# A change to a kernel

A Trainium2 kernel in raw Bass. Each change is traced through the code before it is run; then its result is given, and at the end why.

## The inputs

From the reference program:

~~~python
kernel_name = 'mk_macaron_d1_jaxref_r8_e16eb8'
_drawn_inputs = setup_inputs
def setup_inputs(seed: int=0):
    np.random.seed(seed)
    _w = jnp.asarray
    def _L0_attn_setup():
        import jax, jax.numpy as jnp
        import numpy as np
        B, S, E, H, G = (2, 256, 256, 16, 4)
        D = E // H
        key = jax.random.key(seed)
        ks = jax.random.split(key, 7)
        scale = 1.0 / np.sqrt(E)
        x = jax.random.normal(ks[0], (B, S, E), dtype=jnp.float32)
        Wq = jax.random.normal(ks[1], (H, E, D), dtype=jnp.float32) * scale
        bq = jax.random.normal(ks[2], (H, D), dtype=jnp.float32) * 0.02
        Wk = jax.random.normal(ks[3], (G, E, D), dtype=jnp.float32) * scale
        bk = jax.random.normal(ks[4], (G, D), dtype=jnp.float32) * 0.02
        Wv = jax.random.normal(ks[5], (G, E, D), dtype=jnp.float32) * scale
        bv = jax.random.normal(ks[6], (G, D), dtype=jnp.float32) * 0.02
        return {'x': x, 'Wq': Wq, 'bq': bq, 'Wk': Wk, 'bk': bk, 'Wv': Wv, 'bv': bv}
    _L0_attn_in = _L0_attn_setup()
    def _L0_ffn_setup():
        import jax, jax.numpy as jnp
        import numpy as np
        D_MODEL = 256
        D_EXPERT = 1024
        EPS = 1e-08
        def ternary_quant(w):
            scale = jnp.mean(jnp.abs(w)) + EPS
            q = jnp.clip(jnp.round(w / scale), -1.0, 1.0) * scale
            return w + jax.lax.stop_gradient(q - w)
        key = jax.random.key(seed)
        k_x, k_up, k_gate, k_down = jax.random.split(key, 4)
        std_in = 1.0 / np.sqrt(D_MODEL)
        std_exp = 1.0 / np.sqrt(D_EXPERT)
        return {'x': jax.random.normal(k_x, (4, 256, D_MODEL), dtype=jnp.float32), 'W_up': jax.random.normal(k_up, (D_EXPERT, D_MODEL), dtype=jnp.float32) * std_in, 'W_gate': jax.random.normal(k_gate, (D_EXPERT, D_MODEL), dtype=jnp.float32) * std_in, 'W_down': jax.random.normal(k_down, (D_MODEL, D_EXPERT), dtype=jnp.float32) * std_exp}
    _L0_ffn_in = _L0_ffn_setup()
    _d = {'L0_attn_x': _L0_attn_in['x'], 'L0_attn_Wq': _L0_attn_in['Wq'], 'L0_attn_bq': _L0_attn_in['bq'], 'L0_attn_Wk': _L0_attn_in['Wk'], 'L0_attn_bk': _L0_attn_in['bk'], 'L0_attn_Wv': _L0_attn_in['Wv'], 'L0_attn_bv': _L0_attn_in['bv'], 'L0_ffn_W_up': _L0_ffn_in['W_up'], 'L0_ffn_W_gate': _L0_ffn_in['W_gate'], 'L0_ffn_W_down': _L0_ffn_in['W_down']}
    _x0 = _d['L0_attn_x']
    _d['L0_attn_x'] = jax.random.normal(jax.random.fold_in(jax.random.key(seed), 1), (16, 256, 256), dtype=_x0.dtype)
    del _x0
    return _d
def setup_inputs(seed=0):
    import zlib
    import numpy as np
    out = dict(_drawn_inputs(seed))
    spreads = {}
    factors = {'L0_attn_bq': 8.0, 'L0_attn_bk': 8.0}
    for name, (base, spread) in spreads.items():
        noise = np.random.default_rng([zlib.crc32(name.encode()), seed]).standard_normal(out[name].shape)
        drawn = base * np.exp(spread * noise) if base else spread * noise
        out[name] = jnp.asarray(drawn.astype(out[name].dtype))
    for name, factor in factors.items():
        out[name] = (out[name] * factor).astype(out[name].dtype)
    return out
~~~

## The kernel

This version passes the check below. Parts that the changes do not touch are left out, as marked.

~~~python
from contextlib import ExitStack
import concourse.bass as bass
from concourse import mybir
P = 128
ALU = mybir.AluOpType
ACT = mybir.ActivationFunctionType
AXX = mybir.AxisListType.X
F32 = mybir.dt.float32
F16 = mybir.dt.float16
U32 = mybir.dt.uint32
I32 = mybir.dt.int32
RMAX = bass.bass_isa.ReduceOp.max
# ... lines 13 to 16 left out
MAX_UNIT = 4096.0
EXPONENT_BITS = 0x7F800000
RSQRT_GUESS = 0x5F3759DF
RSTD_STEPS = 12
def macaron_block(nc, x_in, Wq, bq, Wk, bk, Wv, bv, W_up, W_gate, W_down, out):
    NB, S, D = x_in.shape
    H, _, DH = Wq.shape
    G = Wk.shape[0]
    HPG = H // G
# ... lines 26 to 28 left out
    TC = 512
    TT = TC // P
    NC = NB * S // TC
    BC = TC // S
    QT = S // P
    NT = NC * TT
    HH = H // 2
    VW = 32
# ... lines 37 to 41 left out
    with ExitStack() as ctx:
        def sb(name, shape, dt=F32):
            return ctx.enter_context(nc.sbuf_tensor(name, shape, dt))
        def sem(name):
            return ctx.enter_context(nc.semaphore(name))
# ... lines 47 to 65 left out
        bq_col = sb("bq_col", [P, 2])
# ... lines 67 to 73 left out
        mv = sb("mv", [P, TT, 2])
        var = sb("var", [P, TT])
        rstd = sb("rstd", [P, TT])
        newton = sb("newton", [P, 2, TT])
        xn = sb("xn", [P, TT, D])
# ... lines 79 to 87 left out
        q_hi = sb("q_hi", [P, 2, TC], F16)
        q_lo = sb("q_lo", [P, 2, TC], F16)
# ... lines 90 to 92 left out
        q_st = sb("q_st", [P, 2, H, TC], F16)
        k_st = sb("k_st", [P, 2, G, TC], F16)
        k_mx = sb("k_mx", [P, 2, G, TC], F16)
        val = sb("val", [P, 2, TT, G, VW])
        rowmax = sb("rowmax", [P, 2, QT, H])
        sm_out = sb("sm_out", [P, 2, P + S], F16)
        mx_hi = sb("mx_hi", [HH, 2, S], F16)
        mx_32 = sb("mx_32", [HH, 2, S])
        mx_lo = sb("mx_lo", [HH, 2, S], F16)
        o_rec = sb("o_rec", [P, 2, H])
        o_norm = sb("o_norm", [P, 2, D])
        bank = [ctx.enter_context(nc.psum_tensor(f"bank{i}", [P, 512], F32)) for i in range(8)]
# ... lines 105 to 110 stand in the diff
        const_ready = sem("const_ready")
        pool_self = sem("pool_self")
        abs_ready = sem("abs_ready")
        wsum_ready = sem("wsum_ready")
        dve_self = sem("dve_self")
        tern_ready = sem("tern_ready")
        wtr_ready = sem("wtr_ready")
        wT_ready = sem("wT_ready")
        most_ready = sem("most_ready")
        bound_ready = sem("bound_ready")
        attn_w_ready = sem("attn_w_ready")
        ln_stats, ln_mv, ln_rstd = sem("ln_stats"), sem("ln_mv"), sem("ln_rstd")
        xn_ready = sem("xn_ready")
        tr_ready = sem("tr_ready")
        xh_ready, xl_ready = sem("xh_ready"), sem("xl_ready")
        u_ready, g_ready = sem("u_ready"), sem("g_ready")
        silu_ready, hid_ready = sem("silu_ready"), sem("hid_ready")
        hh_ready, hl_ready = sem("hh_ready"), sem("hl_ready")
        acc_ready, res_done = sem("acc_ready"), sem("res_done")
        xT_ready = sem("xT_ready")
        qkv_ready = sem("qkv_ready")
        qkv_hi, qkv_lo = sem("qkv_hi"), sem("qkv_lo")
        vT_ready, vtr_ready, val_ready = sem("vT_ready"), sem("vtr_ready"), sem("val_ready")
        scr_written = sem("scr_written")
        st_loaded = [sem(f"st_loaded{n}") for n in range(2)]
        sm_ready, sm_done = sem("sm_ready"), sem("sm_done")
        mxT_ready, mx_ready, mxlo_ready = sem("mxT_ready"), sem("mx_ready"), sem("mxlo_ready")
        mx_loaded = [sem(f"mx_loaded{n}") for n in range(2)]
        st_ready, exp_done, prob_ready = sem("st_ready"), sem("exp_done"), sem("prob_ready")
        pv_ready, oT_ready = sem("pv_ready"), sem("oT_ready")
        otr_ready, rec_ready, onorm_ready = sem("otr_ready"), sem("rec_ready"), sem("onorm_ready")
        xadd_done = sem("xadd_done")
        out_done = sem("out_done")
        dve_passed, pe_passed, pool_passed = sem("dve_passed"), sem("pe_passed"), sem("pool_passed")
        N_SCR, N_ST = 4, 12
# ... lines 146 to 148 left out
        def _(sp):
# ... lines 150 to 171 left out
            def write_scratch(c, par):
                sp.wait_ge(qkv_lo, 3 * c + 3)
                for part, k_part, q_part in ((0, k_hi, q_hi), (1, k_lo, q_lo)):
                    sp.dma_start(k_scr[par, part].rearrange("g d t -> (g d) t"),
                                 k_part[G * DH:P, :]).then_inc(scr_written, 16)
                    sp.dma_start(q_scr[par, part].rearrange("(m h) d t -> (h d) m t", m=2),
                                 q_part[:, :, :]).then_inc(scr_written, 16)
            def read_scratch(c, par):
                sp.wait_ge(scr_written, 16 * N_SCR * (c + 1))
                for n, (q_part, k_part) in enumerate(((0, 0), (1, 0), (0, 1), (1, 1))):
                    rows = slice(n * DH, (n + 1) * DH)
                    for dst, scr, part in ((k_mx, k_scr, k_part), (k_st, k_scr, k_part), (q_st, q_scr, q_part)):
                        sp.dma_start(dst[rows, par, :, :],
                                     scr[par, part].rearrange("h d t -> d h t")).then_inc(st_loaded[par], 16)
            def load_max(b, k, half):
                par, seq = k // 2 % 2, k % 2
                sp.wait_ge(mxlo_ready, 2 * b + half + 1)
                heads, cols = slice(half * HH, (half + 1) * HH), slice(seq * S, (seq + 1) * S)
                sp.dma_start(q_st[64:65, par, heads, cols], mx_hi[:, half, :]).then_inc(mx_loaded[half], 16)
                sp.dma_start(q_st[65:66, par, heads, cols], mx_lo[:, half, :]).then_inc(mx_loaded[half], 16)
            def attention_pair(pair, last):
                c0 = 2 * pair
                for k in range(4):
# ... lines 195 to 205 stand in the diff
            write_scratch(0, 0)
            read_scratch(0, 0)
            write_scratch(1, 1)
            read_scratch(1, 1)
            load_max(0, 0, 0)
            load_max(0, 0, 1)
            with sp.Fori(0, NC // 2 - 1) as i:
                attention_pair(i, False)
            attention_pair(NC // 2 - 1, True)
            for c in range(NC):
                sp.wait_ge(res_done, 2 + NT + TT * (c + 1))
                sp.dma_start(out_dram[:, TT * c:TT * (c + 1), :],
                             x[:, TT * c:TT * (c + 1), :]).then_inc(out_done, 16)
            sp.wait_ge(out_done, 16 * NC)
        @block.gpsimd
        def _(pool):
# ... lines 222 to 243 left out
            pool.memset(o_norm[:, :, :], 0.0).then_inc(xadd_done, 2)
            pool.wait_ge(xadd_done, 2)
            pool.wait_ge(most_ready, 1)
            pool.partition_all_reduce(qk_bound[:, :], qk_most[:, :], P, RMAX).then_inc(bound_ready, 1)
            def causal(n, par):
                pool.wait_ge(exp_done, 3 * n + 3)
                pool.sem_inc(pool_passed)
                early = prob[:, par, 0:2, :].rearrange("p i (h q) -> p (i h) q", q=S)[:, :, 0:P]
                late = prob[:, par, 2, :].rearrange("p (h q) -> p h q", q=P)
                pool.affine_select(out=early, in_=early, compare_op=ALU.is_ge, fill=0.0, base=0,
                                   pattern=[[0, HPG], [1, P]], channel_multiplier=-1)
                pool.affine_select(out=late, in_=late, compare_op=ALU.is_ge, fill=0.0, base=0,
                                   pattern=[[0, HPG], [1, P]], channel_multiplier=-1).then_inc(prob_ready, 1)
            def max_rest(b, half):
                pool.wait_ge(mx_ready, 2 * b + half + 1)
                if not isinstance(b, int) or b > 0:
                    pool.wait_ge(mx_loaded[half], 32 * b)
                pool.tensor_tensor(mx_lo[:, half, :], mx_32[:, half, :], mx_hi[:, half, :],
                                   ALU.subtract).then_inc(mxlo_ready, 1)
# ... lines 263 to 282 stand in the diff
        @block.scalar
        def _(act):
            def abs_sum(m):
                act.wait_ge(ld_w[m], 16)
                if m:
                    act.wait_ge(abs_ready, m)
                act.activation(w_abs, w_raw[:, m, :], ACT.Abs, accum_out=w_sum[:, m:m + 1]).then_inc(abs_ready, 1)
            def copy_weights(m):
                dst = (wT_up[:, :, :], wT_gate[:, :, :],
                       wT_down[:, :, :].rearrange("p (a n) d -> p a (n d)", a=2))[m]
                for t in range(2):
                    act.wait_ge(wtr_ready, 2 * m + t + 1)
                    act.activation(dst[:, t, :], bank16[2 * m + t], ACT.Copy).then_inc(wT_ready, 1)
            def x_high(n, q, par):
                for d in range(ND):
                    act.wait_ge(tr_ready, 2 * q + d + 1)
                    act.activation(xh[:, par, d, :], TR[d][:, :], ACT.Copy).then_inc(xh_ready, 1)
            def feed_forward(ph):
                def chunk(c, par, nxt):
                    for e in range(NE):
# ... lines 303 to 306 left out
                        act.activation(silu[:, e % 2, :], U[e % 2][:, :], ACT.Silu,
                                       scale=w_scale[:, 0:1]).then_inc(silu_ready, 1)
# ... lines 309 to 322 left out
                chunk(NC - 1, 1, False)
            def xT_copy(c):
                for d in range(ND):
                    act.wait_ge(tr_ready, 2 * (NC + c) + d + 1)
                    act.activation(xT[:, d, :], MI[d][:, :], ACT.Copy).then_inc(xT_ready, 1)
            def project_high(c):
                act.wait_ge(qkv_ready, 3 * c + 1)
                act.activation(vT[:, :], MI[0][0:G * DH, :], ACT.Identity, bias=bkv_col[0:G * DH, :]).then_inc(vT_ready, 1)
                if not (isinstance(c, int) and c == 0):
# ... lines 332 to 341 stand in the diff
                               MI[1][:, 0:TT * G * DH].rearrange("p (t g d) -> p t g d", t=TT, g=G),
                               ACT.Copy).then_inc(val_ready, 1)
            def max_copy(b, half):
# ... lines 345 to 352 stand in the diff
                    act.wait_ge(st_ready, 3 * n + i + 1)
                    act.activation(prob[:, par, i, :], ST[i][:, :], ACT.Exp,
                                   scale=qk_scale[:, 4:5]).then_inc(exp_done, 1)
            def attention_pair(pair, last):
                c0 = 2 * pair
                for k in range(4):
                    b, odd = 2 * c0 + k, k % 2
                    c, par = c0 + k // 2, k // 2
                    for g in range(G):
# ... lines 362 to 390 stand in the diff
            abs_sum(0)
            abs_sum(1)
            copy_weights(0)
            feed_forward(0)
            attention()
            feed_forward(1)
        @block.vector
        def _(dve):
            steps = [0]
            def step(ins):
                steps[0] += 1
                ins.then_inc(dve_self, 1)
                dve.wait_ge(dve_self, steps[0])
            def scale_of(m):
# ... lines 405 to 407 left out
                dve.tensor_scalar(w_thr[:, m, 0:1], w_scale[:, m:m + 1], 0.5, None, ALU.mult)
                step(dve.tensor_scalar(w_thr[:, m, 1:2], w_scale[:, m:m + 1], -0.5, None, ALU.mult))
            def ternary(m):
                if m:
                    dve.wait_ge(wtr_ready, 2 * m)
                step(dve.tensor_scalar(w_neg, w_raw[:, m, :], w_thr[:, m, 1:2], None, ALU.is_lt))
                dve.scalar_tensor_tensor(out=w_tern[:, :], in0=w_raw[:, m, :], scalar=w_thr[:, m, 0:1],
                                         in1=w_neg, op0=ALU.is_gt, op1=ALU.subtract).then_inc(tern_ready, 1)
            def ln_1(q, t0):
                for t in range(TT):
                    ins = dve.bn_stats(stats[:, t, :], x[:, t0 + t, :])
# ... lines 419 to 424 stand in the diff
                ins.then_inc(ln_mv, 1)
            def ln_3(q):
                dve.wait_ge(ln_mv, q + 1)
                dve.tensor_scalar(var[:, :], mv[:, :, 1], LN_EPS, None, ALU.add).then_inc(ln_rstd, 1)
                dve.wait_ge(ln_rstd, RSTD_STEPS * q + 1)
                dve.tensor_scalar(rstd[:, :].bitcast(U32), var[:, :].bitcast(U32), 1, None,
                                  ALU.logical_shift_right).then_inc(ln_rstd, 1)
                dve.wait_ge(ln_rstd, RSTD_STEPS * q + 2)
                dve.tensor_scalar(rstd[:, :].bitcast(I32), rstd[:, :].bitcast(I32), -1.0, float(RSQRT_GUESS),
                                  ALU.mult, ALU.add).then_inc(ln_rstd, 1)
                for n in range(3):
                    dve.wait_ge(ln_rstd, RSTD_STEPS * q + 3 + 3 * n)
                    dve.tensor_tensor(newton[:, 0, :], var[:, :], rstd[:, :], ALU.mult).then_inc(ln_rstd, 1)
                    dve.wait_ge(ln_rstd, RSTD_STEPS * q + 4 + 3 * n)
                    dve.scalar_tensor_tensor(out=newton[:, 1, :], in0=newton[:, 0, :], scalar=-0.5, in1=rstd[:, :],
                                             op0=ALU.mult, op1=ALU.mult).then_inc(ln_rstd, 1)
                    dve.wait_ge(ln_rstd, RSTD_STEPS * q + 5 + 3 * n)
                    dve.scalar_tensor_tensor(out=rstd[:, :], in0=newton[:, 1, :], scalar=1.5, in1=rstd[:, :],
                                             op0=ALU.add, op1=ALU.mult).then_inc(ln_rstd, 1)
            def ln_4(q, t0):
                dve.wait_ge(ln_rstd, RSTD_STEPS * (q + 1))
                if not (isinstance(q, int) and q == 0):
                    dve.wait_ge(tr_ready, 2 * q)
                for t in range(TT):
                    ins = dve.tensor_scalar(xn[:, t, :], x[:, t0 + t, :], mv[:, t, 0:1], rstd[:, t:t + 1],
                                            ALU.subtract, ALU.mult)
                ins.then_inc(xn_ready, 1)
# ... lines 452 to 515 left out
            def scale_projections():
                dve.wait_ge(ld_attn, 16 * 10)
                step(dve.memset(qk_ends[:, :, :], 0.0))
                for n, op in enumerate((ALU.max, ALU.min)):
# ... lines 520 to 522 left out
                    ins = dve.tensor_copy(qk_ends[G * DH:P, n, 3:4], bkv_col[G * DH:P, :])
                step(ins)
                dve.scalar_tensor_tensor(out=qk_most[:, :], in0=qk_ends[:, 1, :], scalar=-1.0, in1=qk_ends[:, 0, :],
                                         op0=ALU.mult, op1=ALU.max).then_inc(most_ready, 1)
# ... lines 527 to 533 left out
                step(dve.tensor_scalar(qk_scale[:, 2:4], qk_scale[:, 2:4], QK_BOUND, None, ALU.mult))
                step(dve.tensor_tensor(qk_scale[:, 5:6], qk_scale[:, 2:3], qk_scale[:, 3:4], ALU.mult))
                step(dve.reciprocal(qk_scale[:, 6:7], qk_scale[:, 5:6]))
                dve.tensor_scalar(qk_scale[:, 4:5], qk_scale[:, 6:7], float(DH) ** -0.5, None,
                                  ALU.mult).then_inc(attn_w_ready, 1)
                all_q = wq[:, :, :].rearrange("p t n -> p (t n)")
                dve.tensor_scalar(all_q, all_q, qk_scale[:, 2:3], None, ALU.mult)
                dve.tensor_scalar(wkv[:, :, G * DH:P], wkv[:, :, G * DH:P], qk_scale[:, 3:4], None,
                                  ALU.mult).then_inc(attn_w_ready, 1)
# ... lines 543 to 558 stand in the diff
                    dve.tensor_tensor_reduce(sm_out[:, j % 2, 0:P], SM[j % 2][:, 0:P], mask[:, P:S], 1.0, MASKED,
# ... lines 560 to 573 stand in the diff
                    b, odd = 2 * c0 + k, k % 2
# ... lines 575 to 595 stand in the diff
                    dve.wait_ge(res_done, 2 + TT * (c + 1))
                    ln_1(q, TT * c)
# ... lines 598 to 609 stand in the diff
                    attention_pair(i, False)
                attention_pair(NC // 2 - 1, True)
            scale_of(0)
            step(dve.reciprocal(h_unit[:, 1:2], w_scale[:, 0:1]))
            step(dve.tensor_scalar(h_unit[:, 0:1], h_unit[:, 1:2], 0.5, None, ALU.mult))
            ternary(0)
            dve.memset(newton[:, :, :], 0.0).then_inc(res_done, 2)
# ... lines 617 to 621 left out
        def _(pe):
# ... lines 623 to 627 left out
            def weight_transposes(m):
                pe.wait_ge(tern_ready, m + 1)
                for t in range(2):
                    for j in range(8):
                        n, d = (j, t) if m < 2 else (4 * t + j // 2, j % 2)
                        at = n * D + d * P if m < 2 else d * F + n * P
                        ins = pe.transpose(bank16[2 * m + t][:, j * P:(j + 1) * P], w_tern[:, at:at + P], ident16[:, :])
                    ins.then_inc(wtr_ready, 1)
            def x_transposes(q, ready):
                pe.wait_ge(xn_ready, q + 1)
                for d in range(ND):
                    for ready_sem, count in ready[d]:
                        pe.wait_ge(ready_sem, count)
                    for t in range(TT):
                        ins = pe.transpose(TR[d][:, t * P:(t + 1) * P], xn[:, t, d * P:(d + 1) * P], ident32[:, :])
                    ins.then_inc(tr_ready, 1)
            def feed_forward(ph):
                def up_gate(s, e, par):
                    for w, banks, done in ((wT_up, U, u_ready), (wT_gate, GT, g_ready)):
                        if not (isinstance(s, int) and s < 2):
                            pe.wait_ge(silu_ready if w is wT_up else hid_ready, s - 1)
                        for d in range(ND):
                            for part in (xh, xl):
                                ins = pe.matmul(banks[e % 2][:, :], w[:, d, e * P:(e + 1) * P], part[:, par, d, :],
                                                start=(d == 0 and part is xh), stop=(d == ND - 1 and part is xl))
                        ins.then_inc(done, 1)
                def down_half(c, par, t, half):
# ... lines 655 to 657 left out
                    for e in range(half * 4, half * 4 + 4):
                        for part in (hh, hl):
                            ins = pe.matmul(ACC[t % 2][:, 0:D], part[:, par, e, t * P:(t + 1) * P], wT_down[:, e, :],
# ... lines 661 to 689 left out
                with pe.Fori(0, NC // 2 - 1) as i:
                    chunk(2 * i + 1, 1, True, True)
                    chunk(2 * i + 2, 0, True, True)
                chunk(NC - 1, 1, True, False)
                pe.wait_ge(hl_ready, 64 * (ph + 1))
                for t in range(TT):
                    down_half(NC - 1, 1, t, 0)
                    down_half(NC - 1, 1, t, 1)
            def project(c, m):
                w = wkv[:, :, :] if m == 0 else wq[:, :, (m - 1) * P:m * P]
# ... lines 700 to 722 stand in the diff
                    for qt in range(QT):
                        at = seq * S
                        ins = pe.matmul(SM[j % 2][:, qt * P:qt * P + (qt + 1) * P],
                                        q_st[:, par, h, at + qt * P:at + (qt + 1) * P],
                                        k_mx[:, par, g, at:at + (qt + 1) * P], start=True, stop=True)
# ... lines 728 to 735 stand in the diff
                par, seq = k // 2 % 2, k % 2
                if g % 2 == 0:
                    pe.wait_ge(mx_loaded[g // 2], 32 * (b + 1))
                at, heads = seq * S, slice(HPG * g, HPG * (g + 1))
                for i in range(3):
                    if not (isinstance(n, int) and n == 0):
                        pe.wait_ge(exp_done, 3 * n + i - 2)
                    if i < 2:
                        keys, queries = at, q_st[:, par, HPG * g + 2 * i:HPG * g + 2 * i + 2, at:at + S]
                    else:
                        keys, queries = at + P, q_st[:, par, heads, at + P:at + S]
                    pe.matmul(ST[i][:, :], k_st[:, par, g, keys:keys + P], queries,
                              start=True, stop=True).then_inc(st_ready, 1)
            def outputs(n, k, g):
                par, seq = k // 2 % 2, k % 2
                pe.wait_ge(prob_ready, n + 1)
                if not (isinstance(n, int) and n == 0):
                    pe.wait_ge(oT_ready, n)
                for j in range(HPG):
                    rows = slice(VW * j, VW * (j + 1))
                    pe.matmul(PV[rows, 0:S], val[:, par, QT * seq, g, :],
                              prob[:, g % 2, j // 2, (j % 2) * S:(j % 2 + 1) * S], start=True, stop=False,
                              tile_position=(0, VW * j))
                for j in range(HPG):
                    rows = slice(VW * j, VW * (j + 1))
                    ins = pe.matmul(PV[rows, P:S], val[:, par, QT * seq + 1, g, :],
                                    prob[:, g % 2, 2, j * P:(j + 1) * P], start=False, stop=True,
                                    tile_position=(0, VW * j))
                ins.then_inc(pv_ready, 1)
            def output_transposes(b, k, prev):
                pe.wait_ge(oT_ready, G * (b + 1))
                for qt in range(QT):
                    pe.wait_ge(*prev[qt])
                    for g in range(G):
                        ins = pe.transpose(MI[qt][:, g * P:(g + 1) * P], oT[:, k % 2, g, qt * P:(qt + 1) * P], ident32[:, :])
                    ins.then_inc(otr_ready, 1)
            def attention_pair(pair, last):
                c0 = 2 * pair
# ... lines 774 to 833 stand in the diff
            pe.wait_ge(const_ready, 1)
            weight_sum(0)
            weight_sum(1)
            weight_transposes(0)
            feed_forward(0)
            attention()
            feed_forward(1)
# ... lines 841 to 859 left out
~~~

## The check

Each version is built for the chip and then run in the instruction-level simulator with its race detector on. The run must end, and the outputs must be finite and agree with the reference within bounds. A version can fail by a data race, a semaphore race, a deadlock, NaN or inf, wrong values, a read of memory that it has not written, or a refusal by the build. The simulator fills memory that was never written with NaN and refuses most reads of bytes that still belong to an earlier tile.

## Change 1, to the kernel above

~~~diff
--- before.py
+++ after.py
@@ -105,6 +105,7 @@
         bank16 = [b[:, :].bitcast(F16) for b in bank]
         U, GT, ACC, TR = bank[0:2], bank[2:4], bank[4:6], bank[6:8]
         SM, ST, PV, MI = bank[0:2], bank[2:5], bank[5], bank[6:8]
+        MT = PV[:, S:2 * S]
         ld_w = [sem(f"ld_w{m}") for m in range(3)]
         ld_x0, ld_x1, ld_xr = sem("ld_x0"), sem("ld_x1"), sem("ld_xr")
         ld_attn = sem("ld_attn")
@@ -195,11 +196,11 @@
                     b, odd = 2 * c0 + k, k % 2
                     c, par = c0 + k // 2, k // 2
                     for g in range(G):
-                        if g in (1, 3) and not (last and k == 3):
+                        if g in (0, 2) and not (last and k == 3):
                             load_max(b + 1, k + 1, g // 2)
+                        if odd and g == 1 and not last:
+                            write_scratch(c + 2, par)
                         if odd and g == 2 and not last:
-                            write_scratch(c + 2, par)
-                        if odd and g == 3 and not last:
                             sp.wait_ge(st_ready, 3 * G * (b + 1))
                             read_scratch(c + 2, par)
             sp.wait_ge(const_ready, 3)
@@ -263,20 +264,35 @@
             def attention_pair(pair, last):
                 c0 = 2 * pair
                 for k in range(4):
-                    b = 2 * c0 + k
+                    b, odd = 2 * c0 + k, k % 2
                     for g in range(G):
                         end = last and k == 3
-                        if not (end and g == 3):
-                            causal(4 * b + g + 1, (g + 1) % 2)
-                        if g in (1, 3) and not end:
+                        if g in (0, 2) and not end:
                             max_rest(b + 1, g // 2)
-                    for qt in range(QT):
-                        pool.wait_ge(onorm_ready, 2 * b + qt + 3)
-                        tile = x[:, 2 * b + qt, :]
-                        pool.tensor_tensor(tile, tile, o_norm[:, qt, :], ALU.add).then_inc(xadd_done, 1)
+                        if not odd and g == 2 and not last:
+                            ln_4(NC + c0 + k // 2 + 2, TT * (c0 + k // 2 + 2))
+                        if not (end and g >= 2):
+                            causal(4 * b + g + 2, g % 2)
+                        if odd and g == 2:
+                            add_outputs(b - 1)
+                    if odd:
+                        add_outputs(b)
+            def add_outputs(b):
+                for qt in range(QT):
+                    pool.wait_ge(onorm_ready, 2 * b + qt + 3)
+                    tile = x[:, 2 * b + qt, :]
+                    pool.tensor_tensor(tile, tile, o_norm[:, qt, :], ALU.add).then_inc(xadd_done, 1)
+            def ln_4(q, t0):
+                pool.wait_ge(ln_rstd, RSTD_STEPS * (q + 1))
+                pool.wait_ge(tr_ready, 2 * q)
+                for t in range(TT):
+                    ins = pool.tensor_scalar(xn[:, t, :], x[:, t0 + t, :], mv[:, t, 0:1], rstd[:, t:t + 1],
+                                             ALU.subtract, ALU.mult)
+                ins.then_inc(xn_ready, 1)
             max_rest(0, 0)
             max_rest(0, 1)
             causal(0, 0)
+            causal(1, 1)
             with pool.Fori(0, NC // 2 - 1) as i:
                 attention_pair(i, False)
             attention_pair(NC // 2 - 1, True)
@@ -332,10 +348,10 @@
                     act.wait_ge(scr_written, 16 * N_SCR * c)
                 act.activation(k_hi[G * DH:P, :], MI[0][G * DH:P, :], ACT.Identity,
                                bias=bkv_col[G * DH:P, :]).then_inc(qkv_hi, 1)
-                for m in range(2):
-                    act.wait_ge(qkv_ready, 3 * c + m + 2)
-                    act.activation(q_hi[:, m, :], MI[1 - m][:, :], ACT.Identity,
-                                   bias=bq_col[:, m:m + 1]).then_inc(qkv_hi, 1)
+            def query_high(c, m):
+                act.wait_ge(qkv_ready, 3 * c + m + 2)
+                act.activation(q_hi[:, m, :], MI[1 - m][:, :], ACT.Identity,
+                               bias=bq_col[:, m:m + 1]).then_inc(qkv_hi, 1)
             def val_copy(c, par):
                 act.wait_ge(vtr_ready, c + 1)
                 act.activation(val[:, par, :, :, 0:DH],
@@ -345,8 +361,8 @@
                 act.wait_ge(mxT_ready, 2 * b + half + 1)
                 if not (isinstance(b, int) and b == 0):
                     act.wait_ge(mx_loaded[half], 32 * b)
-                act.activation(mx_hi[:, half, :], MI[0][0:HH, 0:S], ACT.Copy, scale=-1.0 / MAX_UNIT)
-                act.activation(mx_32[:, half, :], MI[0][0:HH, 0:S], ACT.Copy,
+                act.activation(mx_hi[:, half, :], MT[0:HH, :], ACT.Copy, scale=-1.0 / MAX_UNIT)
+                act.activation(mx_32[:, half, :], MT[0:HH, :], ACT.Copy,
                                scale=-1.0 / MAX_UNIT).then_inc(mx_ready, 1)
             def exps(n, par):
                 for i in range(3):
@@ -362,29 +378,32 @@
                         n, end = 4 * b + g, last and k == 3
                         act.wait_ge(pv_ready, n + 1)
                         act.activation(oT[:, odd, g, :], PV[:, 0:S], ACT.Copy).then_inc(oT_ready, 1)
-                        if odd and g == 3 and not last:
-                            val_copy(c + 2, par)
-                        if g == 3 and not end:
-                            max_copy(b + 1, 1)
-                        if not (end and g == 3):
-                            exps(n + 1, (g + 1) % 2)
-                        if odd and not last:
-                            if g == 0:
+                        if g in (0, 2) and not end:
+                            max_copy(b + 1, g // 2)
+                        if not (end and g >= 2):
+                            exps(n + 2, g % 2)
+                        if not last:
+                            if not odd and g == 3:
                                 xT_copy(c + 2)
-                        if g == 1 and not end:
-                            max_copy(b + 1, 0)
-                        if odd and not last:
-                            if g == 1:
+                            if odd and g == 0:
                                 project_high(c + 2)
+                                query_high(c + 2, 0)
+                            if odd and g == 1:
+                                query_high(c + 2, 1)
+                            if odd and g == 3:
+                                val_copy(c + 2, par)
             def attention():
                 act.wait_ge(attn_w_ready, 3)
                 for c in range(2):
                     xT_copy(c)
                     project_high(c)
+                    query_high(c, 0)
+                    query_high(c, 1)
                     val_copy(c, c)
                 max_copy(0, 0)
                 max_copy(0, 1)
                 exps(0, 0)
+                exps(1, 1)
                 with act.Fori(0, NC // 2 - 1) as i:
                     attention_pair(i, False)
                 attention_pair(NC // 2 - 1, True)
@@ -419,6 +438,8 @@
                 ins.then_inc(ln_stats, 1)
             def ln_2(q):
                 dve.wait_ge(ln_stats, q + 1)
+                if not (isinstance(q, int) and q == 0):
+                    dve.wait_ge(xn_ready, q)
                 dve.sem_inc(dve_passed)
                 for t in range(TT):
                     ins = dve.bn_aggr(mv[:, t, :], stats[:, t, :])
@@ -543,16 +564,16 @@
                 dve.tensor_scalar(bq_col[:, :], bq_col[:, :], qk_scale[:, 2:3], None, ALU.mult)
                 dve.tensor_scalar(bkv_col[G * DH:P, :], bkv_col[G * DH:P, :], qk_scale[G * DH:P, 3:4], None,
                                   ALU.mult).then_inc(attn_w_ready, 1)
-            def project_low(c):
+            def key_low(c):
                 dve.wait_ge(qkv_hi, 3 * c + 1)
                 dve.scalar_tensor_tensor(out=k_lo[G * DH:P, :], in0=MI[0][G * DH:P, :], scalar=bkv_col[G * DH:P, :],
                                          in1=k_hi[G * DH:P, :], op0=ALU.add, op1=ALU.subtract).then_inc(qkv_lo, 1)
-                for m in range(2):
-                    dve.wait_ge(qkv_hi, 3 * c + m + 2)
-                    dve.scalar_tensor_tensor(out=q_lo[:, m, :], in0=MI[1 - m][:, :], scalar=bq_col[:, m:m + 1],
-                                             in1=q_hi[:, m, :], op0=ALU.add, op1=ALU.subtract).then_inc(qkv_lo, 1)
-            def row_max(n, seq_par, g):
-                for j in range(HPG):
+            def query_low(c, m):
+                dve.wait_ge(qkv_hi, 3 * c + m + 2)
+                dve.scalar_tensor_tensor(out=q_lo[:, m, :], in0=MI[1 - m][:, :], scalar=bq_col[:, m:m + 1],
+                                         in1=q_hi[:, m, :], op0=ALU.add, op1=ALU.subtract).then_inc(qkv_lo, 1)
+            def row_max(n, seq_par, g, heads=range(HPG)):
+                for j in heads:
                     h = HPG * g + j
                     dve.wait_ge(sm_ready, HPG * n + j + 1)
                     dve.sem_inc(dve_passed)
@@ -560,14 +581,17 @@
                                              ALU.add, ALU.max, rowmax[:, seq_par, 0, h:h + 1])
                     dve.tensor_tensor_reduce(sm_out[:, j % 2, P:P + S], SM[j % 2][:, P:P + S], mask[:, :], 1.0, MASKED,
                                              ALU.add, ALU.max, rowmax[:, seq_par, 1, h:h + 1]).then_inc(sm_done, 1)
-            def normalise(b, qt):
-                heads = MI[qt][:, :].rearrange("p (h w) -> p h w", w=VW)
-                dve.wait_ge(otr_ready, 2 * b + qt + 1)
-                dve.reciprocal(o_rec[:, qt, :], heads[:, :, DH]).then_inc(rec_ready, 1)
-                dve.wait_ge(rec_ready, 2 * b + qt + 1)
-                dve.wait_ge(xadd_done, 2 * b + qt + 1)
-                dve.tensor_tensor(o_norm[:, qt, :].rearrange("p (h d) -> p h d", d=DH), heads[:, :, 0:DH],
-                                  o_rec[:, qt, :].unsqueeze(2).to_broadcast([P, H, DH]), ALU.mult).then_inc(onorm_ready, 1)
+            def normalise(b):
+                heads = [MI[qt][:, :].rearrange("p (h w) -> p h w", w=VW) for qt in range(QT)]
+                for qt in range(QT):
+                    dve.wait_ge(otr_ready, 2 * b + qt + 1)
+                    dve.reciprocal(o_rec[:, qt, :], heads[qt][:, :, DH]).then_inc(rec_ready, 1)
+                for qt in range(QT):
+                    dve.wait_ge(rec_ready, 2 * b + qt + 1)
+                    dve.wait_ge(xadd_done, 2 * b + qt + 1)
+                    dve.tensor_tensor(o_norm[:, qt, :].rearrange("p (h d) -> p h d", d=DH), heads[qt][:, :, 0:DH],
+                                      o_rec[:, qt, :].unsqueeze(2).to_broadcast([P, H, DH]),
+                                      ALU.mult).then_inc(onorm_ready, 1)
             def attention_pair(pair, last):
                 c0 = 2 * pair
                 for k in range(4):
@@ -575,21 +599,28 @@
                     c = c0 + k // 2
                     q = NC + c + 2
                     for g in range(G):
-                        if not (last and (k == 3 or (k == 2 and g == 3))):
-                            row_max(4 * (b + 1) + g + 1, (k + 1 + (g + 1) // 4) % 2, (g + 1) % 4)
+                        lead = (4 * b + g + 6, (k + (g + 6) // 4) % 2, (g + 2) % 4)
+                        ahead = not (last and (k == 3 or (k == 2 and g >= 2)))
+                        if ahead:
+                            row_max(*lead, range(0, 2))
                         if not odd and not last:
                             if g == 0:
                                 ln_1(q, TT * (c + 2))
                             if g == 1:
                                 ln_2(q)
-                            if g == 2:
                                 ln_3(q)
-                            if g == 3:
-                                ln_4(q, TT * (c + 2))
-                        if odd and g == 1 and not last:
-                            project_low(c + 2)
-                    for qt in range(QT):
-                        normalise(b, qt)
+                        if odd and not last:
+                            if g == 0:
+                                key_low(c + 2)
+                                query_low(c + 2, 0)
+                            if g == 1:
+                                query_low(c + 2, 1)
+                        if odd and g == 2:
+                            normalise(b - 1)
+                        if ahead:
+                            row_max(*lead, range(2, HPG))
+                        if odd and g == 3:
+                            normalise(b)
             def attention():
                 for c in range(2):
                     q = NC + c
@@ -598,12 +629,12 @@
                     ln_2(q)
                     ln_3(q)
                     ln_4(q, TT * c)
-                    project_low(c)
+                    key_low(c)
+                    query_low(c, 0)
+                    query_low(c, 1)
                 dve.wait_ge(const_ready, 2)
-                for g in range(G):
-                    row_max(g, 0, g)
-                row_max(G, 1, 0)
-                dve.wait_ge(mx_ready, 2)
+                for n in range(6):
+                    row_max(n, n // G, n % G)
                 dve.wait_ge(val_ready, 2)
                 dve.memset(o_rec[:, 0, 0:1], 0.0).then_inc(onorm_ready, 2)
                 with dve.Fori(0, NC // 2 - 1) as i:
@@ -700,23 +731,24 @@
                 for d in range(ND):
                     ins = pe.matmul(MI[m % 2][:, :], w[:, d, :], xT[:, d, :], start=(d == 0), stop=(d == ND - 1))
                 ins.then_inc(qkv_ready, 1)
-            def project_all(c):
+            def project_first(c):
                 pe.wait_ge(xT_ready, 2 * c + 2)
                 project(c, 0)
                 project(c, 1)
+            def project_last(c):
                 pe.wait_ge(qkv_lo, 3 * c + 1)
                 project(c, 2)
-            def val_transposes(c):
+            def val_transposes(c, last_reader):
                 pe.wait_ge(vT_ready, c + 1)
-                pe.wait_ge(qkv_lo, 3 * c + 2)
+                pe.wait_ge(*last_reader)
                 pe.sem_inc(pe_passed)
                 for t in range(TT):
                     ins = pe.transpose(MI[1][:, t * G * DH:(t + 1) * G * DH], vT[:, t * P:(t + 1) * P],
                                        ident32[0:G * DH, 0:G * DH])
                 ins.then_inc(vtr_ready, 1)
-            def max_scores(n, k, g):
+            def max_scores(n, k, g, heads=range(HPG)):
                 par, seq = k // 2 % 2, k % 2
-                for j in range(HPG):
+                for j in heads:
                     h = HPG * g + j
                     if not (isinstance(n, int) and n == 0 and j < 2):
                         pe.wait_ge(sm_done, HPG * n + j - 1)
@@ -728,8 +760,10 @@
                     ins.then_inc(sm_ready, 1)
             def max_transposes(b, k, half):
                 pe.wait_ge(sm_done, H * b + HH * (half + 1))
+                if not (isinstance(b, int) and b == 0 and half == 0):
+                    pe.wait_ge(mx_ready, 2 * b + half)
                 for qt in range(QT):
-                    ins = pe.transpose(MI[0][0:HH, qt * P:(qt + 1) * P], rowmax[:, k % 2, qt, half * HH:(half + 1) * HH],
+                    ins = pe.transpose(MT[0:HH, qt * P:(qt + 1) * P], rowmax[:, k % 2, qt, half * HH:(half + 1) * HH],
                                        ident32[:, :])
                 ins.then_inc(mxT_ready, 1)
             def scores(n, b, k, g):
@@ -774,60 +808,59 @@
                 for k in range(4):
                     b, odd = 2 * c0 + k, k % 2
                     c, par = c0 + k // 2, k // 2
-                    prep = odd and not last
                     for g in range(G):
                         n, end = 4 * b + g, last and k == 3
+                        lead = (n + 6, k + (g + 6) // 4, (g + 2) % 4)
+                        ahead = not (end or (last and k == 2 and g >= 2))
+                        if ahead:
+                            if not odd and g == 2:
+                                pe.wait_ge(st_loaded[1 - par], 16 * N_ST * (pair + par + 1))
+                            max_scores(*lead, range(0, 1))
                         if g == 0 and not odd:
                             pe.wait_ge(val_ready, c + 1)
                         outputs(n, k, g)
-                        if prep and g == 3:
-                            val_transposes(c + 2)
-                        if g == 3 and not end:
-                            if prep:
-                                pe.wait_ge(qkv_lo, 3 * (c + 2) + 3)
-                            pe.wait_ge(mx_ready, 2 * (b + 1) + 1)
-                            max_transposes(b + 1, k + 1, 1)
-                        if not (end or (last and k == 2 and g == 3)):
-                            if g == 3 and not odd:
-                                pe.wait_ge(st_loaded[1 - par], 16 * N_ST * (pair + par + 1))
-                            kk = k + 1 + (g + 1) // 4
-                            max_scores(n + G + 1, kk, (g + 1) % 4)
-                        if not (end and g == 3):
-                            scores(n + 1, b + (g + 1) // 4, k + (g + 1) // 4, (g + 1) % 4)
-                        if prep and g == 0:
-                            x_transposes(NC + c + 2, [[(onorm_ready, 2 * b + 1)], [(onorm_ready, 2 * b + 2)]])
-                        if g == 1 and not end:
-                            if prep:
-                                pe.wait_ge(xT_ready, 2 * (c + 2) + 1)
-                            else:
-                                pe.wait_ge(onorm_ready, 2 * b + 1)
-                            max_transposes(b + 1, k + 1, 0)
-                        if prep and g == 1:
-                            pe.wait_ge(mx_ready, 2 * (b + 1) + 1)
-                            project_all(c + 2)
-                    if last and k == 3:
-                        prev = [(onorm_ready, 2 * b + 1), (onorm_ready, 2 * b + 2)]
-                    else:
-                        prev = [(mx_ready, 2 * (b + 1) + 2), (val_ready, c + 3) if prep else (onorm_ready, 2 * b + 2)]
-                    output_transposes(b, k, prev)
+                        if g in (0, 2) and not end:
+                            max_transposes(b + 1, k + 1, g // 2)
+                        if ahead:
+                            max_scores(*lead, range(1, 2))
+                        if not (end and g >= 2):
+                            scores(n + 2, b + (g + 2) // 4, k + (g + 2) // 4, (g + 2) % 4)
+                        if not last:
+                            if not odd and g == 3:
+                                x_transposes(NC + c + 2, [[(onorm_ready, 2 * b + 1)], [(onorm_ready, 2 * b + 2)]])
+                            if odd and g == 0:
+                                project_first(c + 2)
+                            if odd and g == 1:
+                                project_last(c + 2)
+                            if odd and g == 3:
+                                val_transposes(c + 2, (onorm_ready, 2 * b + 2))
+                        if ahead:
+                            max_scores(*lead, range(2, 3))
+                        if odd and g == 2:
+                            output_transposes(b - 1, k - 1, [(onorm_ready, 2 * b - 1), (onorm_ready, 2 * b)] if last
+                                              else [(qkv_lo, 3 * (c + 2) + 3)] * 2)
+                        if ahead:
+                            max_scores(*lead, range(3, HPG))
+                        if odd and g == 3:
+                            output_transposes(b, k, [(onorm_ready, 2 * b + 1),
+                                                     (onorm_ready, 2 * b + 2) if last else (val_ready, c + 3)])
             def attention():
                 pe.wait_ge(attn_w_ready, 3)
                 pe.wait_ge(res_done, NT + 2)
                 for c in range(2):
                     x_transposes(NC + c, [[(xl_ready, 2 * NC)], [(xl_ready, 2 * NC)]] if c == 0
                                  else [[(qkv_lo, 3)], [(val_ready, 1)]])
-                    project_all(c)
-                    val_transposes(c)
+                    project_first(c)
+                    project_last(c)
+                    val_transposes(c, (qkv_lo, 3 * c + 2))
                 pe.wait_ge(st_loaded[0], 16 * N_ST)
-                for g in range(G):
-                    max_scores(g, 0, g)
-                pe.wait_ge(qkv_lo, 6)
-                max_transposes(0, 0, 0)
-                pe.wait_ge(mx_ready, 1)
-                max_transposes(0, 0, 1)
-                max_scores(G, 1, 0)
+                for n in range(6):
+                    max_scores(n, n // G, n % G)
+                    if n in (2, 4):
+                        max_transposes(0, 0, n // 2 - 1)
                 pe.wait_ge(val_ready, 2)
-                scores(0, 0, 0, 0)
+                for n in range(2):
+                    scores(n, 0, 0, n)
                 with pe.Fori(0, NC // 2 - 1) as i:
                     attention_pair(i, False)
                 attention_pair(NC // 2 - 1, True)
~~~

### Trace

1. Hunks in order.
- `MT = PV[:, S:2 * S]`: columns 256 to 511 of bank 5.
- SP: `load_max` moves to g 0, 2, `write_scratch` to odd g 1, `read_scratch` to odd g 2.
- Pool: `max_rest` at g 0, 2; a new `ln_4`; `causal` two ahead; the adds become `add_outputs`.
- ACT: `query_high` split off; `max_copy` reads MT; `exps` two ahead; copies reordered.
- DVE: `ln_2` waits `xn_ready`; `key_low` and `query_low` split; `normalise` regrouped; `row_max` six ahead; the `mx_ready` 2 wait is removed.
- PE: projections split; `max_transposes` writes MT and waits `mx_ready`; `max_scores` by single head; both `output_transposes` move to odd k.

Constants: S=256, H=16, G=4, HPG=4, HH=8, NC=8, NT=32; b runs 0 to 15, n=4b+g.

2. MT shares bank 5 with PV. PE writes the bank in `outputs` (columns 0 to 255, all four quadrants) and `max_transposes` (partitions 0 to 7). ACT reads it in the `oT` copy and in `max_copy`. The Trainium skill, "PSUM — Partial Sum Buffer", states that two engines on one bank and quadrant at once collide even on disjoint columns. So each PE write needs an order against each ACT read.

3. First trip, b=0, g=0. PE issues `outputs(0)`, whose last matmul raises `pv_ready` to 1, then `max_transposes(1, 1, 0)`. That waits `sm_done` ≥ 16+8=24 and `mx_ready` ≥ 2. Both come from the prologue: six `row_max` calls give 24, two `max_copy` calls give 2. ACT does `act.wait_ge(pv_ready, n + 1)` and reads `PV[:, 0:S]`. Does the transpose wait for that copy? `max_transposes` holds no wait on `oT_ready`, and the only PE wait on it in that step is `pe.wait_ge(oT_ready, n)` inside `outputs`, which covers the previous copy and is skipped for n=0 only when n is a Python int. `pv_ready` therefore releases the ACT read of quadrant 0 of bank 5 just as PE begins its transposes into that quadrant. The bytes differ (columns 0 to 255 against 256 to 511), the bank and quadrant do not. Nothing orders the pair.

4. The next pair. `outputs(1)` waits `prob_ready` ≥ 2 and `oT_ready` ≥ 1. `prob_ready` 2 comes from the prologue `causal(1, 1)`. ACT follows the `oT` copy directly with `max_copy(1, 0)`, two reads of MT. Between them PE runs `scores(2)` (waits `exp_done` 4, 5, 6, all prologue, and no `mx_loaded` value beyond 32) and `max_scores` of group 6 and 7, which wait on DVE. None of these depends on `mx_ready` 3. The matmuls of `outputs(1)` into `PV[0:32, 0:S]` are unordered with the MT reads. The first pair recurs at g 0 and 2 for every b up to 14; for b=7, g=2 the wait is `mx_ready` ≥ 17, produced at g=0, again without `oT_ready` 31.

5. MT against itself. The write for (b, half) waits `mx_ready` ≥ 2b+half, the count after the previous `max_copy`; the read waits `mxT_ready` ≥ 2b+half+1. Byte order holds. A transpose's clearing of the written-bits falls between `outputs` groups in PE program order, and each group opens with `start=True`, so the sums are unharmed.

6. Deadlock in the prologue? PE: `max_scores` 0 to 2, `max_transposes(0,0,0)` needs `sm_done` 8, supplied by groups 0 and 1. After n=4, half 1 needs 16 and `mx_ready` 1. `scores(0)` needs `mx_loaded[0]` 32 through Pool `max_rest` and SP `load_max`, which precede the loops. Group 4 and 5 use k=1, par 0, covered by `st_loaded[0]` 192. It runs through.

7. Deadlock in the loop? DVE g=0 does `row_max(6)`, needing `sm_ready` 25, 26. PE gives head 0 before `outputs(0)` and head 1 after the transposes, which need only 24. `scores(4)` at g=2 waits `mx_loaded[0]` ≥ 64, from `load_max(1,1,0)` at g=0, after `max_rest(1,0)` and `max_copy(1,0)`, all g=0. `scores(6)` at b=1, g=0 needs `mx_loaded[1]` 64, from g=2. SP at odd g=2 issues `load_max(b+1, k+1, 1)` and then waits `st_ready` ≥ 12(b+1): for b=1 that is 24, reached by `scores(7)` at g=1 (3·8). The `st_loaded` wait at k=2, g=2 needs 192·(pair+2), from `read_scratch` at k=1. No cycle forms.

8. `read_scratch(c+2, par)` overwrites `q_st`, `k_st`, `k_mx` rows 0 to 63 of par. `st_ready` 24 covers `scores` through 7; `max_scores` on par 0 ended at group 7, earlier in PE order, and matmuls complete in order. Rows 64 and 65 are outside the slices. Covered.

9. Pool `ln_4`. All operands are SBUF, which GpSimd can reach. For q=10 it waits `ln_rstd` 132 (DVE g=1) and `tr_ready` 20. DVE's next `ln_2(11)` waits `xn_ready` ≥ 11 before rewriting `mv`; `rstd` follows through `ln_mv`. Count: `ln_4(10)` raises it to 11. Pool later updates x tiles 8 to 11 in `add_outputs`, many semaphore steps on. This closes on the new wait.

10. MI banks. b=0, g=3: `x_transposes` waits `onorm_ready` 1, 2, given by the memset after `val_ready` 2. The removed `mx_ready` wait guarded MI[0], which `max_copy` no longer reads; DVE's own prologue reads precede the memset. `project_first` waits `xT_ready` 2c+2; `project_last` waits `qkv_lo` 3c+1, and `key_low` follows `qkv_hi`, raised after the `vT` copy on ACT's FIFO. `output_transposes(0)` waits `qkv_lo` 9, all readers. `normalise(0)` raises `onorm_ready` to 3 and 4; `val_transposes` into MI[1] waits 2b+2=4, and `output_transposes(1)` waits 3 for MI[0] and `val_ready` 3 for MI[1]. At b=2, `x_transposes` waits 5, 6, from `normalise(1)`. Last pair, b=13 not last-checked separately: with `last`, b=13 waits 25, 26, from `normalise(11)` (2·11+3, +4). The counts agree.

11. `val_copy(c+2, par)` at odd g=3 follows the wait `pv_ready` n+1, so the last reader of `val[par]` is done. `prob[:, g % 2]` for n+2 is written after the same wait. `oT[:, 0]` is rewritten at b=2, g=0 after `pv_ready` 9, later in PE order than `output_transposes(0)`. `rowmax` parity 0 heads 0 to 3 (group 8, b=0, g=2) are written after `sm_ready` 33, long after the prologue transposes. `o_norm` keeps its `xadd_done` wait: `normalise(1)` needs 3, 4, from `add_outputs(0)` at g=2, which precedes it without a cycle.

12. Weighing. The semaphore counts, MI hand-offs and Pool operands hold. The pairs of steps 3 and 4 put a TensorE write and a ScalarE access on quadrant 0 of bank 5 with no wait between them, first at b=0, g=0, on every schedule as far as ordering goes. The bytes are disjoint, so the doubt is whether the detector judges by bank. The forecast is a PSUM bank conflict on bank 5 in the first loop trip.

Verdict before the run: it fails with a data race (chance of passing: 17 in 100).

### Result

The version failed with a data race.

~~~text
PsumBankConflict: PSUM bank conflict (core 0): Activation READ(bank5) and the earlier PE WRITE(bank5) both use PSUM bank 5, partitions 0-31, and nothing orders them: the earlier instruction is PE instruction #1245 and engine Activation is only synchronized with PE instructions through #1243.
Prior Instruction I-5455 :  PE Matmult out=[dt.float32@bank5_set+384:[[512, 8], [1, 128]]] in=[dt.float32@ident32_set:[[128, 128], [1, 128]], dt.float32@rowmax_set+48:[[64, 128], [1, 8]]] start_tensor_calc=True stop_tensor_calc=True is_transpose=True tile_size=(128, 32) tile_position=(0, 0)  update:S[mxT_ready]++1
Current Instruction I-1153 : ACT Activation wait:S[pv_ready]>=R[Activation_tmp_1150] out=[dt.float32@shared_set+3072:[[6144, 128], [1, 256]]] in=[dt.float32@bank5_set:[[512, 128], [1, 256]], 0, 1, 0] func=ActivationFunctionType.Copy  update:S[oT_ready]++1
~~~

## Trying a fix

Steps 3 and 4 found this. PE #1245 is the last transpose of `max_transposes(1, 1, 0)`; Activation's `oT` copy, synchronized through #1243, shares bank5, partitions 0-31. The transposes need `oT_ready` n+1; odd-g `outputs` need the preceding `max_copy`'s `mx_ready` count.

~~~diff
--- before.py
+++ after.py
@@ -819,6 +819,9 @@
                         if g == 0 and not odd:
                             pe.wait_ge(val_ready, c + 1)
+                        if g in (1, 3) and not end:
+                            pe.wait_ge(mx_ready, 2 * (b + 1) + g // 2 + 1)
                         outputs(n, k, g)
                         if g in (0, 2) and not end:
+                            pe.wait_ge(oT_ready, n + 1)
                             max_transposes(b + 1, k + 1, g // 2)
                         if ahead:
~~~

Each PE write to bank 5 now follows the ACT read before it. `oT_ready` n+1 needs `pv_ready` n+1, already issued; `mx_ready` 2b+3 or 2b+4 comes from the preceding even g. Neither wait closes a cycle. `outputs(0)` is ordered through `exps(0, 0)` and `causal(0, 0)`. The remaining risk is a later fault that the early stop hid, in the MI hand-offs, the Pool `ln_4` or left-out lines. Chance of passing: 82 in 100.

The patched version passed the check.

The run confirms that both waits together close the conflict without a deadlock or a wrong value; the patched version was not run on a chip. They cure the fault and keep every move that the change made. Among the overlaps given up are the transposes beside the `oT` copy, and odd-g `outputs` beside `max_copy`. No run tested either wait alone. The `mx_ready` wait could also stand inside `outputs`.

## Why change 1 failed

The rule that decides the case comes from the Trainium skill, "PSUM — Partial Sum Buffer": two engines on one bank and quadrant at once collide even on disjoint columns. Before the change the max transposes went to `MI[0]`, so PV had bank 5 to itself, and `pv_ready` and `pe.wait_ge(oT_ready, n)` ordered all its accesses in the loop. By the same page, a chip on which the two accesses overlap in time would raise `PSUM_COLLISION` and could return wrong reads.

The trace in hindsight. Step 3 decided it, and its conclusion holds. The message settles the doubt of step 12: the checker does not go by bytes alone. The second pair, in step 4, was not reported, since the run stopped first; by the code it is as real, and the patched version orders it with the `mx_ready` wait. The conclusions of steps 6 to 11 on deadlock, counts and hand-offs agree with the patched version's pass, though its two new waits add order that the failing version lacked.

To carry over. When a change puts a new PSUM region into spare columns of a bank already in use, list every TensorE write and every ScalarE or VectorE access to that bank and quadrant, and find an order between each cross-engine pair, by one semaphore wait or by a chain of waits and queue order; disjoint columns give no protection.
